# A change to a kernel

A Trainium2 kernel in raw Bass for eight cores. Each change is traced through the code before it is run; then its result is given, and at the end why.

## The inputs

From the reference program:

~~~python
kernel_name = 'mk_recurrent_d2_jaxref_1024_7e9f06'
~~~

The reference program's inputs, by name, type and shape, before any split over the cores:

~~~text
L0_attn_x: float32 [8, 4096, 1024]
L0_attn_a_param: float32 [1024]
L0_attn_w_in: float32 [8, 128, 128]
L0_attn_b_in: float32 [8, 128]
L0_attn_w_a: float32 [8, 128, 128]
L0_attn_b_a: float32 [8, 128]
L0_ffn_W1: float32 [4096, 1024]
L0_ffn_b1: float32 [4096]
L0_ffn_W2: float32 [1024, 4096]
L0_ffn_b2: float32 [1024]
L1_attn_ln_gamma: float32 [1024]
L1_attn_ln_beta: float32 [1024]
L1_attn_W_in: float32 [1024, 4232]
L1_attn_b_in: float32 [4232]
L1_attn_A_log: float32 [8]
L1_attn_D_skip: float32 [8]
L1_attn_dt_bias: float32 [8]
L1_attn_W_out: float32 [2048, 1024]
L1_attn_b_out: float32 [1024]
L1_ffn_w_gate: int32 [3072, 1024]
L1_ffn_w_up: int32 [3072, 1024]
L1_ffn_w_down: int32 [1024, 3072]
~~~

## The kernel

This version passes the check below. Parts that the changes do not touch are left out, as marked.

~~~python
import numpy as np
import concourse.bass as bass
import concourse.mybir as mybir
from concourse.bass_utils import run_bass_kernel_spmd
F32 = mybir.dt.float32
BF16 = mybir.dt.bfloat16
I32 = mybir.dt.int32
AF = mybir.ActivationFunctionType
ALU = mybir.AluOpType
AX = mybir.AxisListType
T = 4096
D = 1024
NB = 8
NC = 32
KEEP = 11264 + 192
# ... lines 16 to 18 left out
class Queue:
# ... lines 20 to 25 left out
    def due(self, toks):
        need = {}
        for sem, val in toks:
            if val > self.met.get(sem.name, 0) and val > need.get(sem.name, (None, 0))[1]:
# ... lines 30 to 33 left out
    def do(self, f, *toks, tok=True):
        self.items.append((f, self.due([t for t in toks if t is not None]), tok))
        if tok:
            self.n += 1
            return (self.sem, self.n)
        return None
    def last(self):
# ... lines 41 to 59 left out
class Prog:
    def __init__(self, nc):
# ... lines 62 to 64 left out
        self.PE = Queue(self.sem("s_pe"), False)
        self.DVE = Queue(self.sem("s_dve"), True)
        self.ACT = Queue(self.sem("s_act"), True)
        self.POOL = Queue(self.sem("s_pool"), False)
# ... lines 69 to 71 left out
    def slot(self, name):
        s = Slot(self.sem("d_" + name))
        self.slots.append(s)
        return s
    def dma(self, q, slot, out, in_, *toks):
        slot.n += 1
        sem = slot.sem
        q.do(lambda e: e.dma_start(out=out, in_=in_).then_inc(sem, 16), *toks, tok=False)
        return (sem, 16 * slot.n)
    def all_done(self):
        out = [q.last() for q in (self.PE, self.DVE, self.ACT, self.POOL)]
        return [t for t in out + [s.tok() for s in self.slots] if t is not None]
    def fence(self, queues=None):
        toks = self.all_done()
        for q in queues or (self.PE, self.DVE, self.ACT, self.POOL, self.SP):
            q.do(None, *toks, tok=False)
class Mem:
    def __init__(self, nc, at, end):
        self.nc, self.at, self.end = nc, at, end
    def get(self, name, shape, dt):
        size = int(np.prod(shape[1:])) * (2 if dt == BF16 else 4)
        at = (self.at + 31) // 32 * 32
        assert at + size <= self.end, f"{name}: {at + size - self.end} bytes too many"
        self.at = at + size
        return self.nc.alloc_sbuf_tensor_at(name, shape, dt, offset=at)
def build():
    nc = bass.Bass("TRN2", target_bir_lowering=False)
    P = Prog(nc)
    PE, DVE, ACT, POOL, SP = P.PE, P.DVE, P.ACT, P.POOL, P.SP
    def din(name, shape, dt=F32):
        return nc.dram_tensor(name, shape, dt, kind="ExternalInput").ap()
    def dmid(name, shape, dt):
        return nc.dram_tensor(name, shape, dt, kind="Internal").ap()
# ... lines 105 to 117 left out
    out = nc.dram_tensor("out", [T, D], F32, kind="ExternalOutput").ap()
    h1_d = dmid("h1", [2 * NB, 128, 32, 256], BF16)
    gt_d = dmid("gt", [NB, 8, 128, 2, 512], F32)
    x1_d = dmid("x1", [T, D], F32)
    x1T_d = dmid("x1t", [NB, 128, 8, 512], F32)
    st_d = dmid("st", [NB, 12, 128], F32)
    xn_d = dmid("xn1", [NB, 128, 8, 512], BF16)
# ... lines 125 to 132 left out
    keep = Mem(nc, base, base + KEEP)
    WB = base + KEEP
    X0 = WB + 32 * 4096
    N0 = X0 + 24 * 1024 + 32
    T0 = N0 + 16 * 1024
    S0 = T0 + 8 * 1024
    G0 = S0 + 16 * 1024
    def at(name, shape, dt, offset):
        return nc.alloc_sbuf_tensor_at(name, shape, dt, offset=offset)
    raw = [at(f"raw{k}", [128, 1024], F32, WB + 4096 * k) for k in range(32)]
    WW = at("WW", [128, 32, 2048], BF16, WB)
    WWf = at("WWf", [128, 32, 1024], F32, WB)
    Lh = [at(f"Lh{k}", [128, 1024], BF16, WB + 4096 * k) for k in range(32)]
    Hh = [at(f"Hh{k}", [128, 1024], BF16, WB + 4096 * k + 2048) for k in range(32)]
    psum = [nc.alloc_psum_tensor(f"ps{i}", [128, 512], F32) for i in range(8)]
    psbt = psum[5].bitcast(BF16)
    pf = [None] * 8
    idf = keep.get("idf", [128, 128], F32)
    idb = keep.get("idb", [128, 128], BF16)
    onesf = keep.get("onesf", [128, 128], F32)
    cons = keep.get("cons", [128, 116], F32)
    bcol, b1s, gam, bet = cons[:, 0:16], cons[:, 16:48], cons[:, 48:56], cons[:, 56:64]
    bz, dsk, cst, a_par = cons[:, 64:81], cons[:, 81:89], cons[:, 89:93], cons[:, 93:101]
    b2c = cons[:, 108:116]
    par_at = (keep.at + 31) // 32 * 32
    par = keep.get("par", [128, 64], F32)
    BCm = at("BCm", [128, 128], BF16, par_at)
    mu_all = keep.get("mu_all", [128, 32], F32)
    r_all = keep.get("r_all", [128, 32], F32)
# ... lines 162 to 180 stand in the diff
    mG = Mem(nc, G0, END)
    gw = mG.get("gw", [128, 16, 128], BF16)
    bst = mG.get("bst", [128, 4, 2, 6], F32)
    mv = mG.get("mv", [128, 4, 2], F32)
    ve = mG.get("ve", [128, 4], F32)
    rs = mG.get("rs", [128, 4], F32)
    acc = mG.get("acc", [128, 34], F32)
    thr = mG.get("thr", [128, 4], F32)
    s_c = P.slot("const")
    s_x = [P.slot(f"x{i}") for i in range(6)]
    s_w1 = [P.slot(f"w1_{i}") for i in range(32)]
    xtok = {}
    xfree = [None] * 6
    def a_load(n):
        if n < NC:
            i = n % 6
            xtok[n] = P.dma(SP, s_x[i], xt[i][:], x[n * 128:(n + 1) * 128, :], xfree[i])
    w1_tok = []
    for n in range(4):
        a_load(n)
    for k in range(32):
        fg, dc = k // 8, k % 8
        w1_tok.append(P.dma(SP, s_w1[k], raw[k][:], W1T[dc * 128:(dc + 1) * 128, fg * 1024:(fg + 1) * 1024]))
        if k == 0:
            t_c = P.dma(SP, s_c, cons[:], cons_d)
    s_gw = P.slot("gw")
    t_gw = P.dma(POOL, s_gw, gw.rearrange("p h j -> p (h j)"), gw_d)
    t = POOL.do(lambda g: g.memset(idf[:], 1.0))
    t_id = POOL.do(lambda g: g.affine_select(
        idf[:], idf[:], pattern=[[1, 128]], base=0, channel_multiplier=-1,
        compare_op=ALU.is_equal, fill=0.0), t)
    POOL.do(lambda g: g.memset(onesf[:], 1.0))
    POOL.do(lambda g: g.memset(mhalf[:], -0.5))
    t = POOL.do(lambda g: g.memset(tri[:], 1.0))
    t = POOL.do(lambda g: g.affine_select(
        tri[:], tri[:], pattern=[[1, 128]], base=0, channel_multiplier=-1,
        compare_op=ALU.is_ge, fill=0.0), t)
    t_const = POOL.do(lambda g: g.tensor_copy(idb[:], idf[:]), t_id)
# ... lines 219 to 223 left out
    def w1_sum(k):
        if k % 2:
            j = (k // 2) % 3
            t = junk_free[j] = ACT.do(lambda s: s.activation(
                hst[j].rearrange("p c f t -> p (c f t)"), raw[k][:], AF.Abs, accum_out=acc[:, k:k + 1]),
                w1_tok[k], junk_free[j])
        else:
            t = DVE.do(lambda v: v.tensor_reduce(acc[:, k:k + 1], raw[k][:], axis=AX.X, op=ALU.add,
                                                 apply_absolute_value=True), w1_tok[k])
        t_abs.append(t)
    def w_total(a0, a1, toks):
        return DVE.do(lambda v: v.tensor_reduce(acc[:, 33:34], acc[:, a0:a1], axis=AX.X, op=ALU.add), *toks)
    def w_threshold(col, bank, t):
        t = PE.do(lambda e: e.matmul(psum[bank][:, 0:1], onesf[:], acc[:, 33:34], start=True, stop=True),
                  t, t_const, pf[bank])
        t = DVE.do(lambda v: v.tensor_scalar(thr[:, col:col + 1], psum[bank][:, 0:1],
                                             0.5 / (4096 * 1024), 0.5e-8, op0=ALU.mult, op1=ALU.max), t)
# ... lines 241 to 243 left out
    def ternary(dst, src, col, *toks):
        t = DVE.do(lambda v: v.tensor_scalar(lt[:], src, thr[:, col + 1:col + 2], None, op0=ALU.is_lt),
                   lt_free[0], *toks)
        lt_free[0] = DVE.do(lambda v: v.scalar_tensor_tensor(dst, src, thr[:, col:col + 1], lt[:],
                                                             op0=ALU.is_gt, op1=ALU.subtract), t)
        return lt_free[0]
    def w1_tern(k, c0, n, H, *toks):
        src = raw[k][:, c0:c0 + n]
        t = ACT.do(lambda s: s.activation(H, src, AF.Sign, bias=thr[:, 0:1]), *toks)
        return DVE.do(lambda v: v.scalar_tensor_tensor(Lh[k][:, c0:c0 + n], src, thr[:, 0:1], H,
                                                       op0=ALU.is_gt, op1=ALU.min), t)
# ... lines 255 to 262 stand in the diff
    def a_stat(b, tt):
        n = b * 4 + tt
        i = n % 6
        for hf in range(2):
            t = DVE.do(lambda v, hf=hf: v.bn_stats(
                bst[:, tt, hf, :], xt[i][:, hf * 512:(hf + 1) * 512]), xtok[n])
        return DVE.do(lambda v: v.bn_aggr(mv[:, tt, :], bst[:, tt].rearrange("p a c -> p (a c)")), t)
    def a_rstd(t):
        t = DVE.do(lambda v: v.tensor_scalar_add(ve[:], mv[:, :, 1], EPS), t)
        return POOL.do(lambda g: g.tensor_tensor(rs[:], ve[:], mhalf[:, 0:4], op=ALU.pow), t, t_const)
    def a_apply(b, t_rs):
        for tt in range(4):
            n = b * 4 + tt
            i = n % 6
            lnx[n] = DVE.do(lambda v, tt=tt, i=i: v.tensor_scalar(
                xt[i][:], xt[i][:], mv[:, tt, 0:1], rs[:, tt:tt + 1],
                op0=ALU.subtract, op1=ALU.mult), t_rs)
    def a_trans(b, k):
        bk = 3 + k % 3
        for tt in range(4):
            n = b * 4 + tt
            t = PE.do(lambda e, tt=tt, n=n: e.transpose(
                psum[bk][:, tt * 128:(tt + 1) * 128], xt[n % 6][:, k * 128:(k + 1) * 128], idf[:]),
                pf[bk], lnx[n], t_const)
# ... lines 287 to 295 stand in the diff
                psum[6 + gi][:], gw[:, gi * 8 + k, :], xnT[b % 2][:, k, :], start=True, stop=True),
                t_gw, tr_evac[(b, k)], pf[6 + gi])
# ... lines 298 to 310 stand in the diff
    t_w1 = {}
    def a_ffn(b, ft):
        n = b * 32 + ft
        i = n % 3 if b < NB - 1 else ft % 8
        for dc in range(8):
            w = (t_w1h[(ft // 4, dc)] if ft < 8 else t_w1[(ft // 8, dc)], tr_evac[(b, dc)]) + ((pf[i],) if dc == 0 else ())
# ... lines 317 to 320 left out
        pf[i] = ACT.do(lambda s: s.activation(
            hst[j][:, :, ft % 2, :], psum[i].rearrange("p (c t) -> p c t", t=256), AF.Gelu,
            bias=b1s[:, ft:ft + 1]), t, hst_free[j])
        if ft % 2:
            f0 = ft - 1
            hst_free[j] = P.dma(SP, s_h[j], h1_d[b * 2:(b + 1) * 2, :, f0:f0 + 2, :].rearrange("c p f t -> p c (f t)"),
                                hst[j].rearrange("p c f t -> p c (f t)"), pf[i])
        if ft == 31:
            xnT_free[b % 2] = t
            h1st[b] = list(hst_free)
        if b == NB - 1 and ft in (7, 15):
            h1_free[ft // 8] = t
    s_w2 = [P.slot(f"w2{i}") for i in range(2)]
# ... lines 334 to 338 left out
    def a_w2load(n):
        if n < 64:
            f = n % 32
            w2_tok[n] = P.dma(POOL, s_w2[n % 2], wst[n % 2][:], W2T[f * 128:(f + 1) * 128, :], *w2free[n % 2])
    def a_w2():
# ... lines 344 to 353 left out
        if n < 32:
            t = DVE.do(lambda v: v.tensor_reduce(
                acc[:, f:f + 1], wst[i][:], axis=AX.X, op=ALU.add, apply_absolute_value=True), td)
# ... lines 357 to 370 left out
    t = ACT.do(lambda s: s.activation(pc(1), pc(1), AF.Exp, scale=-1.0), t)
    t = ACT.do(lambda s: s.activation(pc(1), pc(1), AF.Ln, bias=1.0), t)
    tA = ACT.do(lambda s: s.activation(cst[:, 3:4], cst[:, 2:3], AF.Exp))
    t = DVE.do(lambda v: v.scalar_tensor_tensor(pc(2), a_par, 0.0, pc(1), op0=ALU.max, op1=ALU.add), t)
    t = DVE.do(lambda v: v.tensor_scalar_add(pc(2), pc(2), 1e-3), t)
    DVE.do(lambda v: v.tensor_scalar_mul(pc(3), pc(2), -0.5), t)
    DVE.do(lambda v: v.tensor_scalar_mul(pc(4), pc(2), -1.0), t)
    t = DVE.do(lambda v: v.reciprocal(pc(7), pc(2)), t)
    DVE.do(lambda v: v.tensor_scalar(pc(5), pc(7), -2.0 * L1M, -1.0, op0=ALU.mult, op1=ALU.add), t)
    DVE.do(lambda v: v.tensor_scalar_mul(pc(6), pc(7), -2.0 * LN7), t)
# ... lines 381 to 388 stand in the diff
        if k == 5:
            t_rs = a_rstd(t_st)
        w1_sum(k)
        if k == 7:
            a_apply(0, t_rs)
            a_trans(0, 0)
        if k > 7 and k % 3 == 2:
            j = (k - 8) // 3
            if j < 7:
# ... lines 398 to 404 stand in the diff
    sgn = [at(f"sgn{i}", [128, 1024], BF16, S0 + 6144 + 2048 * i) for i in range(3)]
    sgn_free = [None] * 3
    t_w1h = {}
    for h in range(2):
        for dc in range(8):
            j = dc % 3
# ... lines 411 to 417 left out
    sv = [at("sv0", [128, 8, 512], F32, X0), at("sv1", [128, 8, 512], F32, S0)]
    gv = [at(f"gv{i}", [128, 512], F32, X0 + 16384 + 2048 * i) for i in range(2)]
    cl = [at("cl0", [128, 514], F32, X0 + 20480), at("cl1", [128, 514], F32, G0 + 2176)]
    rd = at("rd", [128, 512], F32, X0 + 22560)
    h1s = [WW[:, 8 * i:8 * i + 8, 0:1024] for i in range(2)]
    xr = [at(f"xr{i}", [128, 512], F32, T0 + 2048 * i) for i in range(3)]
    rd3 = at("rd3", [128, 512], F32, T0 + 6144)
    mG = Mem(nc, G0, END)
    wtl = mG.get("wtl", [128, 8, 136], BF16)
    gv += [at(f"gv{i}", [128, 512], F32, WB + 4096 * (26 + i)) for i in (2, 3)]
    rdl = [rd] + [at(f"rd{i}", [128, 512], F32, WB + 4096 * (29 + i)) for i in (1, 2)] + [rd3]
    s_gv = [P.slot(f"gv{i}") for i in range(4)]
    s_sv = [[P.slot(f"sv{i}_{j}") for j in range(2)] for i in range(2)]
# ... lines 431 to 433 left out
    rec_tok, scar_tok = {}, {}
# ... lines 435 to 441 left out
    def b_gvload(n):
        if n < NB * 8:
            i = gvi(n)
            gv_tok[n] = P.dma(SP, s_gv[i], gv[i][:], gt_d[n // 8, n % 8, :, 0, :], *gv_free[i], gt_tok[divmod(n, 8)])
    def b_svload(n):
        if n < NB * 8:
            b, k = divmod(n, 8)
            sv_tok[n] = P.dma(SP, s_sv[b % 2][k % 2], sv[b % 2][:, k, :], gt_d[b, k, :, 1, :],
                              *sv_free[b % 2][k // 4], *((sv_tok[n - 2],) if k > 1 else ()))
    rex = {}
    car_tok = [None] * 8
    scar = at("scar", [128, 8], F32, sst_at + 896)
    def b_recI(n):
        if n < NB * 8:
            ci_tok[n] = POOL.do(lambda g: g.tensor_copy(cl[n % 2][:, 0:2], car[:, n % 8, :]),
                                *cl_free[n % 2], car_tok[n % 8])
    def b_recA(n):
        b, k = divmod(n, 8)
        G, r, i, L = gv[gvi(n)], rdl[rdi(n)], rdi(n), cl[n % 2]
        lim = bass.AP(par[:].tensor, 48 + k, [[64, 128], [0, 512]])
        tc = DVE.do(lambda v: v.tensor_tensor_scan(
            L[:, 2:514], G[:], lim, L[:, 1:2], op0=ALU.add, op1=ALU.min), gv_tok[n], ci_tok[n])
        td = DVE.do(lambda v: v.tensor_sub(r[:], L[:, 1:513], L[:, 0:512]), tc, rd_free[i])
        car_tok[k] = POOL.do(lambda g: g.tensor_copy(car[:, k, :], L[:, 512:514]), tc)
        cl_free[n % 2] = (td, car_tok[k])
        ta = ACT.do(lambda s: s.activation(G[:], G[:], AF.Exp, scale=par[:, 32 + k:33 + k]), tc)
        tr = ACT.do(lambda s: s.activation(r[:], r[:], AF.Exp, scale=par[:, 24 + k:25 + k]), td)
        rex[n] = (ta, tr)
    def b_recM(n):
        G = gv[gvi(n)]
        ta, tr = rex[n]
        ta = ACT.do(lambda s: s.activation(G[:], G[:], AF.Ln, scale=-0.25, bias=zq[:, 1:2]), ta, t_q)
        ta = ACT.do(lambda s: s.activation(G[:], G[:], AF.Exp, scale=0.5), ta)
        rex[n] = (ta, tr)
    def b_recC(n):
        b, k = divmod(n, 8)
        G, r, i = gv[gvi(n)], rdl[rdi(n)], rdi(n)
        S = sv[b % 2][:, k, :]
        ta, tr = rex[n]
        tm = DVE.do(lambda v: v.tensor_mul(S, S, G[:]), ta, sv_tok[n])
        gv_free[gvi(n)] = (tm,)
        tm = DVE.do(lambda v: v.tensor_scalar_add(S, S, 1e-7), tm)
# ... lines 484 to 490 stand in the diff
    s_xo = [P.slot(f"xo{i}") for i in range(3)]
    xr_free = [None] * 3
    xr_tok = {}
    xo_tok = {}
    def b_load(n):
        if n < 2 * NB:
            h1_tok[n] = P.dma(SP, s_h1[n % 2], h1s[n % 2], h1_d[n].rearrange("p (a f) t -> p a (f t)", a=8),
                              h1_free[n % 2], *h1st[n // 2])
    def b_xload(g):
        if g < 2 * NC:
            xr_tok[g] = P.dma(SP, s_xr[g % 3], xr[g % 3][:], xT_d[g // 4, g % 4], xr_free[g % 3])
    def b_early(q):
        if q == 0:
            free = tuple(xfree)
            gv_free[0] = gv_free[1] = sv_free[0][0] = sv_free[0][1] = free
            rd_free[0] = xfree[(NB * 4 - 1) % 6]
            cl_free[0] = free
            cl_free[1] = (gate_tok[0],)
            rd_free[3] = thx_free[1]
            xr_free[0] = xr_free[1] = thx_free[0]
            xr_free[2] = thx_free[1]
# ... lines 512 to 533 left out
    for b in range(NB):
        nxt = b + 1 < NB
        for q in range(16):
# ... lines 537 to 543 left out
            if nxt:
# ... lines 545 to 556 left out
                if q in (3, 5, 14, 15):
                    a_load((b + 2) * 4 + (3, 5, 14, 15).index(q))
# ... lines 559 to 564 left out
    assert w2["n"] == 64
    endA = (PE.last(), DVE.last())
# ... lines 567 to 576 left out
    wn = [at(f"wn{i}", [128, 1024], BF16, N0 + 2048 * i) for i in range(8)]
    s_wr = [P.slot("winx"), P.slot("winz")]
    win_todo = [(dc, q) for q in (4, 3, 2) for dc in range(8)] + [(dc, 0) for dc in range(4)]
    win_todo += [(dc, 1) for dc in range(8)] + [(dc, 0) for dc in range(4, 8)]
    def b_winload(*toks):
        dc, q = win_todo.pop(0)
        c0 = q * 1024
        n = 136 if q == 4 else 1024
        win["t"] = P.dma(POOL, s_wr[q < 2], winp(dc, c0, n), Win[dc * 128:(dc + 1) * 128, c0:c0 + n], *endA, *toks)
        return win["t"]
    win = {}
    dn_tok = {}
    def b_down(g):
        hb, p = divmod(g, 4)
        bk = g % 6
        H = h1s[hb % 2].rearrange("p a (f t) -> p a f t", t=256)
        for e in range(2):
            fb = 2 * p + e
            for f in range(32):
                t = PE.do(lambda q, f=f, fb=fb, e=e: q.matmul(
                    psum[bk][:, e * 256:(e + 1) * 256], Hh[f][:, fb * 128:(fb + 1) * 128], H[:, f // 4, f % 4, :],
                    start=(f == 0), stop=(f == 31)),
                    h1_tok[hb], pf[bk], t_w2[f], tok=(f == 31 and e == 1))
        if p == 3:
            h1_free[hb % 2] = t
        dn_tok[g] = t
    def b_silu(g):
        p = g % 4
        bk = g % 6
        for e in range(2):
            sl = slice(e * 256, (e + 1) * 256)
            pf[bk] = ACT.do(lambda s, e=e, sl=sl: s.activation(
                psum[bk][:, sl], psum[bk][:, sl], AF.Silu, bias=b2c[:, 2 * p + e:2 * p + e + 1]), dn_tok[g])
    def b_tail(g):
        hb, p = divmod(g, 4)
        b, half = divmod(hb, 2)
        bk = g % 6
        S = sv[b % 2][:, 2 * p:2 * p + 2, half * 256:(half + 1) * 256]
        n = b * 8 + 2 * p
        tm = pf[bk] = DVE.do(lambda v: v.tensor_mul(S, S, psum[bk].rearrange("p (e t) -> p e t", e=2)),
                             pf[bk], rec_tok[n], rec_tok[n + 1], scar_tok[n], scar_tok[n + 1])
        X = xr[g % 3].rearrange("p (e t) -> p e t", e=2)
        ta = DVE.do(lambda v: v.tensor_add(X, X, S), tm, xr_tok[g])
        if half and p % 2:
# ... lines 621 to 627 stand in the diff
    zst = [at(f"zst{i}", [128, 4, 2, 128], BF16, T0 + 2048 * i) for i in range(2)]
    xst = [at(f"xst{i}", [128, 512], BF16, T0 + 4096 + 1024 * i) for i in range(2)]
    dts = at("dts", [128, 512], F32, S0)[64:72, :]
    Bf = at("Bf", [64, T], BF16, S0)
    CC = at("CC", [128, T], BF16, S0 + 8192)
    mG = Mem(nc, G0 + 2176, END)
# ... lines 634 to 640 stand in the diff
    def uTk(b, k):
# ... lines 642 to 676 stand in the diff
                                                 xq[i][:, c * 128:(c + 1) * 128], idf[:]),
                      xq_tok[j], pf[bk], tok=(c == 3))
        for c in range(4):
            td = DVE.do(lambda v, c=c: v.bn_stats(sst[:, c, k, :], psum[bk][:, c * 128:(c + 1) * 128]), t, st_prev[0])
        sst_tok[b] = td
        t = pf[bk] = ACT.do(lambda s: s.activation(xq[i][:], psum[bk][:], AF.Copy), td)
# ... lines 683 to 689 stand in the diff
        sl = slice(b * 4, (b + 1) * 4)
        t0 = DVE.do(lambda v: v.tensor_copy(st12[:, 0, :], smv[:, :, 0]), t)
        DVE.do(lambda v: v.tensor_copy(mu_all[:, sl], smv[:, :, 0]))
        DVE.do(lambda v: v.tensor_scalar_add(ssm[:, 0, :], smv[:, :, 1], EPS))
        t = DVE.do(lambda v: v.tensor_scalar(ssm[:, 1, :], smv[:, :, 1], 1.0 + EPS, EPS * EPS,
# ... lines 695 to 712 stand in the diff
        tu = DVE.do(lambda v: v.tensor_mul(U, X[:], rows[:, 2, :]), *uT_free[b % 2])
        xq_free[i] = (tu,)
        if k == 7:
            row_free[0] = (tu,)
        uT_tok[b] = ACT.do(lambda s: s.activation(U, U, AF.Identity, scale=gam[:, k:k + 1], bias=bet[:, k:k + 1]), tu)
        t = P.dma(POOL, s_xb[k % 2], xn_d[b, :, k, :], xb[k % 2][:], tx)
        xb_free[k % 2] = (t,)
        if k > 5:
            xn_tok[b] = xb_free[0] + xb_free[1]
# ... lines 722 to 725 left out
    s_bx = P.slot("bx")
# ... lines 727 to 732 left out
    for i in range(NC):
        m = 2 * i + 8
        last = i - (NC - 4)
# ... lines 736 to 738 left out
        if m + 2 < NB * 8:
# ... lines 740 to 750 left out
        if m < NB * 8:
# ... lines 752 to 755 left out
            for n in (m + 2, m + 3):
                b_svload(n)
        if i:
            b_xload(2 * i + 1)
            b_xload(2 * i + 2)
        if last == 0:
# ... lines 762 to 794 stand in the diff
    for e in range(2):
        b_silu(2 * NC - 2 + e)
    for e in range(2):
        b_tail(2 * NC - 2 + e)
    while win_todo:
        b_winload(PE.last())
    t_win = win["t"]
# ... lines 802 to 809 stand in the diff
        return tiles[3 * dc + c // 1024][:, c % 1024:c % 1024 + 128]
    gu_todo = [(half, dc, i) for half in range(2) for dc in range(8) for i in range(4)]
    s_gu = [P.slot("gu0"), P.slot("gu1")]
    t_gu = [None, None]
    def gu_load(*toks):
        half, dc, i = gu_todo.pop(0)
        src, c0, n, tile, d0 = ((wgT, 0, 1024, 0, 0), (wgT, 1024, 512, 1, 0),
                                (wuT, 0, 512, 1, 512), (wuT, 512, 1024, 2, 0))[i]
        t_gu[half] = P.dma(POOL, s_gu[half], (Hh, Lh)[half][3 * dc + tile][:, d0:d0 + n],
                           src[dc * 128:(dc + 1) * 128, half * 1536 + c0:half * 1536 + c0 + n], *toks)
# ... lines 820 to 824 left out
    s_z = [P.slot(f"z{i}") for i in range(2)]
    xst_free = [endB, endB]
    s_xs = [P.slot(f"xs{i}") for i in range(2)]
    dts_free = [endB]
    s_dt = P.slot("dt")
    dt_tok, bc_tok, btk_tok, z_tok, xs_tok = {}, {}, {}, {}, {}
    def c_small(b):
# ... lines 832 to 837 left out
        dt_tok[b] = P.dma(SP, s_dt, dt_d[b * 4:(b + 1) * 4].rearrange("c h t -> h c t"),
# ... lines 839 to 845 left out
        sl = slice(b * 512, (b + 1) * 512)
        ACT.do(lambda s: s.activation(Bf[:, sl], psum[i2][0:64, :], AF.Identity, bias=bz[0:64, 16:17]), t, *endB)
        ACT.do(lambda s: s.activation(CC[0:64, sl], psum[i2][64:128, :], AF.Identity, bias=bz[64:128, 16:17]))
        bc_tok[b] = pf[i2] = ACT.do(lambda s: s.activation(CC[64:128, sl], psum[i2][64:128, :], AF.Identity,
                                                           bias=bz[64:128, 16:17]))
# ... lines 851 to 856 left out
        pf[5] = btk_tok[b] = DVE.do(lambda v: v.tensor_copy(
            Btok[:, b * 4:(b + 1) * 4, :].rearrange("p c n -> p (c n)"), psbt[:, 0:256]), t)
    def c_z(b, ft):
# ... lines 860 to 866 left out
        pf[i] = ACT.do(lambda s: s.activation(
            zst[j][:, :, ft % 2, :], psum[i].rearrange("p (c t) -> p c t", t=128), AF.Silu,
            bias=bz[:, ft:ft + 1]), t, *z_free[j])
        if ft % 2:
            t = P.dma(SP, s_z[j], z_d[b * 4:(b + 1) * 4, :, ft - 1:ft + 1, :].rearrange("c p f t -> p c (f t)"),
# ... lines 872 to 877 left out
    def c_xs(b, tt, fb):
# ... lines 879 to 885 left out
        pf[i] = DVE.do(lambda v: v.tensor_add(xst[j][:], psum[i][:], WWf[:, 28 + fb, 0:512]),
                       t, *xst_free[j], t_bx)
        t = P.dma(SP, s_xs[j], xs_d[b * 4 + tt, :, fb * 512:(fb + 1) * 512], xst[j][:], pf[i])
# ... lines 889 to 892 left out
    def c_mid(g, bank):
        c0 = g * 16
        sl = P.slot(f"mid{g}")
        t = P.dma(SP, sl, R[0][:], dt_d[c0:c0 + 16].rearrange("c h t -> (c h) t"),
# ... lines 897 to 899 left out
        t1 = ACT.do(lambda s: s.activation(R[1][:], R[0][:], AF.Abs), t)
        t1 = ACT.do(lambda s: s.activation(R[1][:], R[1][:], AF.Exp, scale=-1.0), t1)
        t1 = ACT.do(lambda s: s.activation(R[1][:], R[1][:], AF.Ln, bias=1.0), t1)
        yield
        t = DVE.do(lambda v: v.scalar_tensor_tensor(R[0][:], R[0][:], 0.0, R[1][:], op0=ALU.max, op1=ALU.add), t1)
        t1 = DVE.do(lambda v: v.tensor_scalar(R[1][:], R[0][:], cst[:, 3:4], None, op0=ALU.mult), t, t_nA)
        zer = bass.AP(zq[:].tensor, 0, [[2, 128], [0, 128]])
        tL = DVE.do(lambda v: v.tensor_tensor_scan(R[2][:], R[1][:], zer, 0.0, op0=ALU.add, op1=ALU.add), t1)
        t_mid[("L", g)] = P.dma(SP, sl, L_d[c0:c0 + 16].rearrange("c h t -> (c h) t"), R[2][:], tL)
# ... lines 909 to 912 left out
        tw = ACT.do(lambda s: s.activation(R[1][:], R[0][:], AF.Exp, scale=-1.0, bias=R[2][:, 127:128]), tp)
        yield
        i = bank()
        PE.do(lambda e: e.transpose(psum[i][:, 0:128], R[0][:], idf[:]), tp, pf[i])
        PE.do(lambda e: e.transpose(psum[i][:, 128:256], R[1][:], idf[:]), tw)
        te = PE.do(lambda e: e.transpose(psum[i][0:1, 256:384], R[2][:, 127:128], idf[:]))
# ... lines 919 to 931 left out
    xg = [at("xg0", [128, 8, 512], BF16, X0), at("xg1", [128, 8, 512], BF16, N0)]
    Lb = [at("Lb0", [128, 8, 128], F32, X0 + 8192), at("Lb1", [128, 8, 128], F32, N0 + 8192)]
    xsc = [at("xsc0", [128, 2048], BF16, X0 + 12288), at("xsc1", [128, 2048], BF16, N0 + 12288)]
    zc = [at("zc0", [128, 16, 128], BF16, X0 + 16384), at("zc1", [128, 16, 128], BF16, T0)]
    yst = [at("yst0", [128, 16, 128], BF16, X0 + 20480), at("yst1", [128, 16, 128], BF16, T0 + 4096)]
    def hi(k):
        return WB + 4096 * k + 2048
    def lo(k):
        return WB + 4096 * k
# ... lines 941 to 952 left out
    s_sc = [[P.slot(f"sc{i}_{j}") for j in range(3)] for i in range(2)]
    sc_tok = {}
    sc_free = [[()] * 3 for _ in range(2)]
    def d_load(c):
# ... lines 957 to 959 left out
        sc_tok[c] = (
            P.dma(SP, s_sc[i][0], Lb[i][:], bass.AP(L_d.tensor, c * 1024, [[0, 128], [1, 1024]]).rearrange(
                "p (h t) -> p h t", t=128), *sc_free[i][0], t_mid[("L", c // 16)]),
            P.dma(SP, s_sc[i][1], xsc[i][:], xs_d[c], *sc_free[i][1], *xs_tok[c]),
            P.dma(SP, s_sc[i][2], zc[i][:], z_d[c], *sc_free[i][2], *z_tok[c // 4]))
# ... lines 965 to 983 left out
    def d_prep(c):
        i = c % 2
        g, cc = c // 16, c % 16
        sl = slice(c * 128, (c + 1) * 128)
        t = PE.do(lambda e: e.matmul(psum[7][:, 0:128], Bf[:, sl], CC[0:64, sl], start=True, stop=True), pf[7])
        t = pf[7] = DVE.do(lambda v: v.tensor_mul(BCm[:], psum[7][:, 0:128], tri[:]), t)
        bcb = bass.AP(BCm[:].tensor, 0, [[128, 128], [0, 8], [1, 128]])
        t = mx_free[i] = DVE.do(lambda v: v.tensor_mul(sct[:], Mx[i][:], bcb), t, mx_tok[c], sct_free[0])
        t1 = DVE.do(lambda v: v.tensor_add(sct[:], sct[:], DI[:]), t)
        for e in range(2):
            ccb = bass.AP(CC[:].tensor, 64 * e * T + c * 128, [[T, 64], [0, 4], [1, 128]])
            t2 = el_free[0] = DVE.do(lambda v, e=e, ccb=ccb: v.tensor_mul(
                Cx[64 * e:64 * e + 64, :, e, :], eL[64 * e:64 * e + 64], ccb), el_tok[c], cx_free[0], t_st0)
        btb = bass.AP(Btok[:].tensor, c * 64, [[NC * 64, 128], [0, 8], [1, 64]])
        wtb = bass.AP(wsT[g][:].tensor, cc * 8, [[128, 128], [1, 8], [0, 64]])
        t3 = DVE.do(lambda v: v.tensor_mul(Bw[:], btb, wtb), bw_free[0], btk_tok[c // 4])
        ready[c] = (t1, t2, t3)
# ... lines 1001 to 1003 left out
    s_y = [P.slot(f"y{i}") for i in range(2)]
    yt, y_tok = {}, {}
    def d_ypair(c, j):
        i = c % 2
        bk = 4 + j % 2
        X = xsc[i]
        for hf in range(2):
            PE.do(lambda q, hf=hf: q.matmul(
                psum[bk][:, hf * 256:(hf + 1) * 256], stb[:, j * 256 + hf * 128:j * 256 + (hf + 1) * 128],
                Cx[:, j].rearrange("p e t -> p (e t)"), start=True, stop=False),
                ready[c][1], stb_tok[0], pf[bk], tok=False)
            for e in range(2):
                h = 2 * j + e
                t = PE.do(lambda q, h=h, hf=hf, e=e: q.matmul(
                    psum[bk][:, hf * 256 + e * 128:hf * 256 + (e + 1) * 128],
# ... lines 1019 to 1022 left out
        pf[bk] = DVE.do(lambda v: v.tensor_mul(
            by_head(yst[i]), psum[bk].rearrange("p (f e t) -> p f e t", f=2, e=2), by_head(zc[i])),
            t, sc_tok[c][2], *yst_free[i])
        yt[c] = t
        if j == 3:
            cx_free[0] = sct_free[0] = t
            sc_free[i][2] = (pf[bk],)
            y_tok[c] = P.dma(POOL, s_y[i], y_d[c], yst[i][:], pf[bk])
            yst_free[i] = (y_tok[c],)
    def d_state(c, q):
# ... lines 1033 to 1040 left out
        for j in (2 * q, 2 * q + 1):
            S = stf[q][:, (j % 2) * 256:(j % 2 + 1) * 256]
            pf[6] = DVE.do(lambda v, j=j, S=S: v.scalar_tensor_tensor(
                S, S, decS[:, c, j:j + 1], psum[6][:, (j % 2) * 256:(j % 2 + 1) * 256],
                op0=ALU.mult, op1=ALU.add), t, t_mid[c // 16])
# ... lines 1046 to 1050 left out
    s_xg = [P.slot(f"xg{i}") for i in range(2)]
    xg_tok, xg_free = {}, [(), ()]
    def g_load(n):
        if n < 2 * NB:
            b = n % NB
            xg_tok[n] = P.dma(SP, s_xg[n % 2], xg[n % 2].rearrange("p k t -> p (k t)"),
                              xn_d[b].rearrange("p k t -> p (k t)"), *xg_free[n % 2], *xn_tok[b])
# ... lines 1058 to 1073 stand in the diff
            if q < 16:
                c_xs(b, q // 4, q % 4)
            else:
                c_z(b, q - 16)
            if q == 1:
                c_btok(b)
            if b == NB - 1:
                if q == 0:
                    free = row_free[0] + xb_free[0] + xb_free[1] + uT_free[0]
                    xg_free[0] = free
                    sc_free[0] = [free] * 3
# ... lines 1085 to 1090 stand in the diff
                    d_prep(0)
            if b == 4 and q % 5 == 2 and q < 30:
                if q == 2:
                    mid = c_mid(0, c_bank)
                next(mid)
    assert gu_todo[0][0] == 1
    endC = (PE.last(), DVE.last(), ACT.last()) + z_tok[NB - 1] + xs_tok[NC - 1]
    xg_free[1] = (PE.last(),)
    sc_free[1] = [endC] * 3
    yst_free[1] = endC
    s_wd = P.slot("wd")
    s_wo = P.slot("wo")
    wd = Hh[0:24]
    wo = [Lh[k] for k in (28, 29, 30, 31)]
    wo.append(at("wo_g", [128, 1024], BF16, G0))
    wo.append(at("wo_x", [128, 1024], BF16, X0 + 6144))
# ... lines 1107 to 1111 left out
    s_hg = [P.slot(f"hg{i}") for i in range(3)]
    hg_tok = {}
    gcnt = [0]
    def g_ft(p, b, ft):
        n = p * NB + b
# ... lines 1117 to 1124 left out
        pf[i] = ts = ACT.do(lambda s: s.activation(sg[i][:], psum[i][:], AF.Silu, scale=1.0 / 127.0),
# ... lines 1126 to 1132 left out
        if ft % 2:
            f0 = p * 12 + ft - 1
            t2 = P.dma(POOL, s_hg[j], hg_d[b * 4:(b + 1) * 4, :, f0:f0 + 2, :].rearrange("c p f t -> p c (f t)"),
                       hgs[j].rearrange("p c f t -> p c (f t)"), pf[2 + i])
            hgs_free[j] = (t2,)
# ... lines 1138 to 1140 left out
    hl = [at(f"hl{i}", [128, 24, 128], BF16, o) for i, o in enumerate((X0, X0 + 8192, N0 + 8192))]
    yl = [at(f"yl{i}", [128, 16, 128], BF16, o) for i, o in enumerate((X0 + 16384, X0 + 20480, T0))]
    xl = [at(f"xl{i}", [128, 1024], F32, o) for i, o in enumerate((S0, S0 + 4096, T0 + 4096))]
    bo = at("bo", [128, 1024], F32, S0 + 8192)
    sx = [at(f"sx{i}", [128, 512], F32, S0 + 12288 + 2048 * i) for i in range(2)]
    gx = [at(f"gx{i}", [128, 512], F32, N0 + 2048 * i) for i in range(2)]
    s_e = [[P.slot(f"e{i}_{j}") for j in range(4)] for i in range(3)]
    e_tok = {}
    e_free = [[()] * 3 for _ in range(3)]
    def e_loady(n):
        e_tok[(0, n)] = P.dma(SP, s_e[n % 3][0], yl[n % 3][:], y_d[n], *e_free[n % 3][0], y_tok[n])
    def e_loadh(n):
        e_tok[(1, n)] = P.dma(SP, s_e[n % 3][1], hl[n % 3][:], hg_d[n], *e_free[n % 3][1],
                              *hg_tok[n // 4], *hg_tok[NB + n // 4])
    def e_loadx(n):
        e_tok[(2, n)] = P.dma(SP, s_e[n % 3][2], xl[n % 3][:], x1_d[n * 128:(n + 1) * 128, :], *e_free[n % 3][2],
                              *x1_tok[n // 4])
    def wo_load(*toks):
        f = wo_todo.pop(0)
        wot["t"] = P.dma(POOL, s_wo, wo[f][:], Wo[f * 128:(f + 1) * 128, :], *toks)
    wot = {}
    d_load(1)
    for n in range(2 * NB):
        p, b = n // NB, n % NB
        g_load(n + 1)
        if n == 2 * NB - 1:
            e_free[0][1] = xg_free[0]
            e_loadh(0)
        for q in range(2):
# ... lines 1170 to 1192 left out
            if n < 4:
                for _ in range(4):
                    gu_load(*endC[:1])
            elif n < 7 and len(wo_todo) > 11:
                wo_load(endC[0], endC[1])
            elif NB <= n < NB + 4:
                for _ in range(3):
                    fd = wd_todo.pop(0)
                    t_wd = P.dma(POOL, s_wd, wd[fd][:], wdT[fd * 128:(fd + 1) * 128, :], *endP)
            if c == NC - 2:
# ... lines 1203 to 1209 left out
                s_bo = P.slot("bo")
                t_bo = P.dma(SP, s_bo, bo[:], bass.AP(bo_r.tensor, 0, [[0, 128], [1, 1024]]), *e_free[0][2])
# ... lines 1212 to 1215 left out
        if n == NB - 1:
            endP = (PE.last(),)
    while wo_todo:
        wo_load(PE.last())
# ... lines 1220 to 1233 left out
    def e_down(n, hf):
# ... lines 1235 to 1237 left out
        sl = slice(hf * 512, (hf + 1) * 512)
        for f in range(24):
            td = PE.do(lambda e, f=f: e.matmul(psum[bd][:], hl[i][:, f, :], wd[f][:, sl],
# ... lines 1241 to 1245 left out
    def e_out(n, hf):
# ... lines 1247 to 1249 left out
        sl = slice(hf * 512, (hf + 1) * 512)
        for f in range(16):
            to = PE.do(lambda e, f=f: e.matmul(psum[bo_][:], yl[i][:, f, :], wo[f][:, sl],
# ... lines 1253 to 1257 left out
        X = xl[i][:, sl]
        t = DVE.do(lambda v: v.tensor_scalar(sx[k][:], X, mu_all[:, n:n + 1], r_all[:, n:n + 1],
                                             op0=ALU.subtract, op1=ALU.mult), e_tok[(2, n)], *sx_free[k])
        t = DVE.do(lambda v: v.tensor_add(sx[k][:], sx[k][:], bo[:, sl]), t, t_bo)
        t = pf[bo_] = DVE.do(lambda v: v.tensor_add(sx[k][:], sx[k][:], psum[bo_][:]), t, to)
        tg = pf[bd] = ACT.do(lambda s: s.activation(gx[k][:], psum[bd][:], AF.Silu,
                                                    scale=1.0 / (127.0 * 127.0)), ed_tok[g], *gx_free[k])
# ... lines 1265 to 1283 left out
    with nc.Block() as block:
        @block.gpsimd
        def _(e):
            POOL.play(e)
        @block.sync
        def _(e):
            SP.play(e)
        @block.tensor
        def _(e):
            PE.play(e)
        @block.vector
        def _(e):
            DVE.play(e)
        @block.scalar
        def _(e):
# ... lines 1299 to 1332 left out
~~~

## The check

Each version is built for the chip and then run in the instruction-level simulator with its race detector on. The run must end, and the outputs must be finite and agree with the reference within bounds. A version can fail by a data race, a semaphore race, a deadlock, NaN or inf, wrong values, a read of memory that it has not written, or a refusal by the build. The simulator fills memory that was never written with NaN and refuses most reads of bytes that still belong to an earlier tile.

## Change 1, to the kernel above

~~~diff
--- before.py
+++ after.py
@@ -162,19 +162,23 @@
     mhalf = keep.get("mhalf", [128, 8], F32)
     zq = keep.get("zq", [128, 2], F32)
     car = keep.get("car", [128, 8, 2], F32)
+    btok_at = (keep.at + 31) // 32 * 32
     Btok = keep.get("Btok", [128, NC, 64], BF16)
+    ws_at = (keep.at + 31) // 32 * 32
     wsT, LpT, sst_at = [], [], 0
     for i in range(2):
         sst_at = (keep.at + 31) // 32 * 32
         wsT.append(keep.get(f"wsT{i}", [128, 128], F32))
         LpT.append(keep.get(f"LpT{i}", [128, 128], F32))
     decS = keep.get("decS", [128, NC, 4], F32)
+    di_at = (keep.at + 31) // 32 * 32
     DI = keep.get("DI", [128, 8, 128], BF16)
     tri = keep.get("tri", [128, 128], BF16)
     xt = [at(f"xt{i}", [128, 1024], F32, X0 + 4096 * i) for i in range(6)]
     xnT = [at(f"xnT{i}", [128, 8, 512], BF16, N0 + 8192 * i) for i in range(2)]
-    thx = [at(f"thx{i}", [128, 2, 512], F32, o)
-           for i, o in enumerate((T0, T0 + 4096, X0 + 16384, X0 + 20480))]
+    thx = [at(f"thx{i}", [128, 2, 512], F32, T0 + 4096 * i) for i in range(2)]
+    thx0 = [at(f"thx0_{i}", [128, 2, 512], F32, o) for i, o in enumerate((
+        X0 + 16384, X0 + 20480, N0 + 8192, N0 + 12288, btok_at, ws_at))] + thx
     hst = [at(f"hst{i}", [128, 2, 2, 256], BF16, S0 + 2048 * i) for i in range(3)]
     wst = [at(f"wst{i}", [128, 1024], F32, S0 + 6144 + 4096 * i) for i in range(2)]
     lt = at("lt", [128, 1024], BF16, S0 + 14336)
@@ -255,8 +259,8 @@
     lnx = {}
     xnT_free = [None, None]
     tr_evac = {}
-    thx_free = [None] * 4
-    s_gt = [P.slot(f"gt{i}") for i in range(4)]
+    thx_free = [None] * 2
+    s_gt = [P.slot(f"gt{i}") for i in range(8)]
     gate_tok = {}
     gt_tok = {}
     h1st = {}
@@ -287,9 +291,10 @@
             if k == 7:
                 xfree[n % 6] = t
         tr_evac[(b, k)] = ACT.do(lambda s: s.activation(xnT[b % 2][:, k, :], psum[bk][:], AF.Copy),
-                                 t, xnT_free[b % 2])
+                                 t, xnT_free[b % 2], *(xn1_free if b == 1 else ()))
     def a_gates(b, k):
-        j = k % 2 if b else k % 4
+        j = k % 2
+        G, fr = (thx[j], thx_free[j]) if b else (thx0[k], None)
         bk = 3 + k % 3
         for gi in (1, 0):
             gate_tok[gi] = PE.do(lambda e, gi=gi: e.matmul(
@@ -298,13 +303,17 @@
         th = {}
         for gi in (1, 0):
             th[gi] = pf[6 + gi] = ACT.do(lambda s, gi=gi: s.activation(
-                thx[j][:, 1 - gi, :], psum[6 + gi][:], AF.Tanh, scale=0.5,
-                bias=bcol[:, 8 * gi + k:8 * gi + k + 1]), gate_tok[gi], thx_free[j], t_par)
-        t1 = DVE.do(lambda v: v.tensor_scalar(thx[j][:, 0, :], thx[j][:, 0, :],
+                G[:, 1 - gi, :], psum[6 + gi][:], AF.Tanh, scale=0.5,
+                bias=bcol[:, 8 * gi + k:8 * gi + k + 1]), gate_tok[gi], fr, t_par)
+        t1 = DVE.do(lambda v: v.tensor_scalar(G[:, 0, :], G[:, 0, :],
                                               par[:, 40 + k:41 + k], 1.0, op0=ALU.max, op1=ALU.add), th[1], t_par)
         t2 = pf[bk] = DVE.do(lambda v: v.scalar_tensor_tensor(
-            thx[j][:, 1, :], thx[j][:, 1, :], 1.0, psum[bk][:], op0=ALU.add, op1=ALU.mult), th[0])
-        thx_free[j] = gt_tok[(b, k)] = P.dma(POOL, s_gt[j], gt_d[b, k], thx[j][:], t1, t2)
+            G[:, 1, :], G[:, 1, :], 1.0, psum[bk][:], op0=ALU.add, op1=ALU.mult), th[0])
+        if b:
+            thx_free[j] = gt_tok[(b, k)] = P.dma(POOL, s_gt[j], gt_d[b, k], G[:], t1, t2)
+        else:
+            gt0[k] = (t1, t2)
+    gt0 = {}
     h1_free = [None, None]
     hst_free = [None] * 3
     s_h = [P.slot(f"h{i}") for i in range(3)]
@@ -381,8 +390,6 @@
     t_nA = DVE.do(lambda v: v.tensor_scalar_mul(cst[:, 3:4], cst[:, 3:4], -1.0), tA)
     t_bdt = DVE.do(lambda v: v.tensor_add(cst[:, 0:1], cst[:, 0:1], cst[:, 1:2]))
     t_par = DVE.do(lambda v: v.tensor_scalar_mul(bcol, bcol, 0.5))
-    for h in range(8):
-        DVE.do(lambda v, h=h: v.tensor_scalar_mul(DI[:, h, :], idf[:], dsk[:, h:h + 1]), t_const)
     for k in range(2, 32):
         if k < 6:
             t_st = a_stat(0, k - 2)
@@ -398,7 +405,11 @@
                 a_trans(0, j + 1)
             a_gates(0, j)
     hst_free = list(junk_free)
-    xfree[4], xfree[5] = thx_free[2:]
+    for k in range(8):
+        gt_tok[(0, k)] = P.dma(POOL, s_gt[(k + 2) % 8], gt_d[0, k], thx0[k][:], *gt0[k], w1_tok[31])
+    xfree[4], xfree[5] = gt_tok[(0, 0)], gt_tok[(0, 1)]
+    xn1_free = (gt_tok[(0, 2)], gt_tok[(0, 3)])
+    thx_free = [gt_tok[(0, 6)], gt_tok[(0, 7)]]
     for n in range(4, 8):
         a_load(n)
     t_thr1 = w_threshold(0, 7, w_total(0, 32, t_abs))
@@ -484,7 +495,8 @@
         init = 0.0 if b == 0 else scar[:, k:k + 1]
         rec_tok[n] = rd_free[i] = DVE.do(lambda v: v.tensor_tensor_scan(
             S, r[:], S, init, op0=ALU.mult, op1=ALU.add), tm, tr, scar_tok.get(n - 8))
-        scar_tok[n] = POOL.do(lambda g: g.tensor_copy(scar[:, k:k + 1], S[:, 511:512]), rec_tok[n])
+        scar_tok[n] = POOL.do(lambda g: g.tensor_copy(scar[:, k:k + 1], S[:, 511:512]), rec_tok[n],
+                              gt_tok[(0, 5)])
     s_h1 = [P.slot(f"h1l{i}") for i in range(2)]
     h1_tok = {}
     s_xr = [P.slot(f"xr{i}") for i in range(3)]
@@ -621,7 +633,8 @@
             sv_free[b % 2][p // 2] = (ta,)
         xr_free[g % 3] = xo_tok[g] = P.dma(POOL, s_xo[g % 3], x1T_d[b, :, 2 * p:2 * p + 2, half * 256:(half + 1) * 256],
                                            X, ta)
-    xq = [at(f"xq{i}", [128, 512], F32, o) for i, o in enumerate((X0, X0 + 2048, X0 + 4096, X0 + 6144, T0 + 6144))]
+    xq = [at(f"xq{i}", [128, 512], F32, o) for i, o in enumerate(
+        (X0, X0 + 2048, X0 + 4096, X0 + 6144, T0 + 6144, *(WB + 4096 * k for k in range(24, 28))))]
     rows = at("rows", [128, 3, 512], F32, X0 + 8192)
     xb = [at(f"xb{i}", [128, 512], BF16, X0 + 14336 + 1024 * i) for i in range(2)]
     uT0 = at("uT0", [128, 8, 512], BF16, X0 + 16384)
@@ -634,7 +647,7 @@
     R = [mG.get(f"R{i}", [128, 128], F32) for i in range(3)]
     Bw = mG.get("Bw", [128, 8, 64], BF16)
     sst = at("sst", [128, 4, 8, 6], F32, sst_at)
-    srow = at("srow", [12, 128], F32, G0 + 2176 + 1536)
+    srow = at("srow", [12, 128], F32, di_at)
     smv = at("smv", [128, 4, 2], F32, sst_at + 768)
     ssm = at("ssm", [128, 2, 4], F32, sst_at + 800)
     st12 = at("st12", [128, 3, 4], F32, sst_at + 832)
@@ -642,35 +655,40 @@
         if b % 2 == 0:
             return uT0[:, k, :]
         return Lh[8 + k // 2][:, (k % 2) * 512:(k % 2) * 512 + 512]
-    s_xq = [P.slot(f"xq{i}") for i in range(5)]
-    s_xw = [P.slot(f"xw{i}") for i in range(5)]
+    lnq = [("s", b, k, 5 + (b * 8 + k) % 4) for b in range(2) for k in range(8)]
+    lnq += [("a", 0, k, k % 4) for k in range(8)]
+    for b in range(NB):
+        if b + 2 < NB:
+            lnq += [("s", b + 2, k) for k in range(8)]
+        if b + 1 < NB:
+            lnq += [("a", b + 1, k) for k in range(8)]
+    lnq = [e if len(e) == 4 else e + ((n - 24) % 5,) for n, e in enumerate(lnq)]
+    s_xq = [P.slot(f"xq{i}") for i in range(9)]
+    s_xw = [P.slot(f"xw{i}") for i in range(9)]
     s_xb = [P.slot(f"xb{i}") for i in range(2)]
     s_row = [P.slot("row0"), P.slot("row1")]
-    xq_free = [()] * 5
+    xq_free = [()] * 9
     xq_tok = {}
     xq_n = [0, 0]
-    x1_tok, xn_tok, row_tok = {}, {}, {}
+    x1_tok, xn_tok, row_tok, st_tok = {}, {}, {}, {}
     row_free, st_prev = [()], [None]
     xb_free = [(), ()]
     sst_tok = {}
     uT_tok = {}
     uT_free = [(), ()]
-    def xqi(j):
-        return j % 4 if j < 16 else j % 5
     def c_load():
         j = xq_n[0]
-        if j >= 16 * NB:
+        if j >= len(lnq):
             return
         xq_n[0] += 1
-        b, k = j // 16, j % 8
-        i = xqi(j)
+        _, b, k, i = lnq[j]
         xq_tok[j] = P.dma(POOL, s_xq[i], xq[i][:], x1T_d[b, :, k, :], *xq_free[i],
                           *(xo_tok[b * 8 + h * 4 + k // 2] for h in range(2)))
-    def c_stat(b, k):
+    def c_stat():
         j = xq_n[1]
         xq_n[1] += 1
-        assert j % 16 == k and j // 16 == b
-        i = xqi(j)
+        kind, b, k, i = lnq[j]
+        assert kind == "s"
         bk = 6 + k % 2
         for c in range(4):
             t = PE.do(lambda e, c=c: e.transpose(psum[bk][:, c * 128:(c + 1) * 128],
@@ -683,7 +701,7 @@
         xq_free[i] = (P.dma(POOL, s_xw[i], x1_d[b * 512:(b + 1) * 512, k * 128:(k + 1) * 128].rearrange(
             "(c p) f -> p c f", p=128), xq[i].rearrange("p (c f) -> p c f", f=128), t),)
         x1_tok[b] = x1_tok.get(b, ()) + xq_free[i]
-    def c_rows(b, *toks):
+    def c_rowa(b):
         for c in range(4):
             t = DVE.do(lambda v, c=c: v.bn_aggr(smv[:, c, :], sst[:, c].rearrange("p a c -> p (a c)")), sst_tok[b])
         st_prev[0] = t
@@ -695,18 +713,23 @@
                                              op0=ALU.mult, op1=ALU.add))
         t = POOL.do(lambda g: g.tensor_tensor(st12[:, 1:3, :].rearrange("p a c -> p (a c)"),
                                               ssm.rearrange("p a c -> p (a c)"), mhalf[:], op=ALU.pow), t)
+        return t0, t
+    def c_rowb(b, t0, t):
+        sl = slice(b * 4, (b + 1) * 4)
         DVE.do(lambda v: v.tensor_copy(r_all[:, sl], st12[:, 1, :]), t)
         t = PE.do(lambda e: e.transpose(psum[7][0:12, 0:128], st12.rearrange("p a c -> p (a c)"), idf[:]),
                   t, t0, pf[7])
-        t = pf[7] = DVE.do(lambda v: v.tensor_copy(srow[:], psum[7][0:12, 0:128]), t, row_tok.get(b - 1), *toks)
-        t = P.dma(POOL, s_row[0], st_d[b], srow[:], t)
+        t = pf[7] = DVE.do(lambda v: v.tensor_copy(srow[:], psum[7][0:12, 0:128]), t, st_tok.get(b - 1),
+                           gt_tok[(0, 5)])
+        st_tok[b] = P.dma(POOL, s_row[0], st_d[b], srow[:], t)
+    def c_rowl(b):
         row_tok[b] = P.dma(POOL, s_row[1], rows.rearrange("p a t -> p (a t)"),
-                           bass.AP(st_d.tensor, b * 1536, [[0, 128], [1, 1536]]), t, *row_free[0])
-    def c_app(b, k):
+                           bass.AP(st_d.tensor, b * 1536, [[0, 128], [1, 1536]]), st_tok[b], *row_free[0])
+    def c_app():
         j = xq_n[1]
         xq_n[1] += 1
-        assert j % 16 == 8 + k and j // 16 == b
-        i = xqi(j)
+        kind, b, k, i = lnq[j]
+        assert kind == "a"
         X, U = xq[i], uTk(b, k)
         t = DVE.do(lambda v: v.tensor_sub(X[:], X[:], rows[:, 0, :]), xq_tok[j], row_tok[b])
         tx = DVE.do(lambda v: v.tensor_mul(xb[k % 2][:], X[:], rows[:, 1, :]), t, *xb_free[k % 2])
@@ -762,33 +785,33 @@
             free = sv_free[0][0] + sv_free[0][1] + (rec_tok[NB * 8 - 1],)
             xq_free[0:4] = [free] * 4
             row_free[0] = xb_free[0] = xb_free[1] = uT_free[0] = free
+            c_rowl(0)
             for _ in range(4):
                 c_load()
             t_bx = P.dma(SP, s_bx, WWf[:, 28:32, 0:512], bass.AP(binx.tensor, 0, [[0, 128], [512, 4], [1, 512]]),
                          rec_tok[NB * 8 - 1])
-        for e in range(2):
-            b_down(2 * i + e)
-            if last == 0 and e == 1:
-                for k in range(4):
-                    c_stat(0, k)
-                for k in range(4):
-                    c_load()
-            if last == 1 and e == 1:
-                for k in range(4, 8):
-                    c_stat(0, k)
-            if last == 2 and e == 0:
-                c_rows(0, scar_tok[NB * 8 - 1], car_tok[7])
-                for k in range(4):
-                    c_load()
-            if last == 3:
-                for k in range(4 * e, 4 * e + 4):
-                    c_app(0, k)
-                    if e == 0:
-                        c_load()
-        if last < 0 and len(win_todo) > 12:
+        if 6 <= i < 9:
+            c_load()
+        b_down(2 * i)
+        if 9 <= i < 25:
+            c_stat()
+            if i < 22:
+                c_load()
+        if i in (17, 25):
+            ln_t = c_rowa((i - 17) // 8)
+        if i in (18, 26):
+            c_rowb((i - 18) // 8, *ln_t)
+        if last > 0:
+            for _ in range((3, 3, 2)[last - 1]):
+                c_app()
+                c_load()
+        b_down(2 * i + 1)
+        if last < 0 and len(win_todo) > 16:
             t = b_winload()
             if len(win_todo) == 16:
                 t_winx = t
+        elif i >= 26 and len(win_todo) > 12:
+            b_winload(*(xq_free[5] + xq_free[6] + xq_free[7] + xq_free[8]))
         if last >= 2:
             for _ in range(4):
                 b_winload(dn_tok[2 * (NC - 2) - 1])
@@ -802,8 +825,7 @@
     endB = (PE.last(), DVE.last(), ACT.last()) + tuple(xr_free)
     xq_free[4] = endB
     uT_free[1] = endB
-    for _ in range(5):
-        c_load()
+    c_rowl(1)
     def gu(half, which, dc, ft):
         c = which * 1536 + ft * 128
         tiles = (Hh, Lh)[half]
@@ -1058,16 +1080,19 @@
     for b in range(NB):
         c_small(b)
         for q in range(32):
-            if b + 1 < NB:
-                if q in (0, 1, 2, 3, 4, 9, 10, 11):
-                    c_stat(b + 1, (0, 1, 2, 3, 4, 9, 10, 11).index(q))
-                if q in (5, 6, 7, 8, 9, 13, 14, 15):
-                    c_load()
-                if q == 12:
-                    c_rows(b + 1)
-                if q in (20, 21, 23, 24, 26, 27, 29, 30):
-                    c_app(b + 1, (20, 21, 23, 24, 26, 27, 29, 30).index(q))
-                    c_load()
+            if q % 2 == 0 and (b + 2 < NB if q < 16 else b + 1 < NB):
+                if q < 16:
+                    c_stat()
+                else:
+                    c_app()
+                c_load()
+            if b + 2 < NB:
+                if q == 18:
+                    ln_t = c_rowa(b + 2)
+                if q == 22:
+                    c_rowb(b + 2, *ln_t)
+                if q == 31:
+                    c_rowl(b + 2)
             if b < 2 and q % 2 == 0 or b == 0 and q < 16:
                 if gu_todo and gu_todo[0][0] == 0:
                     gu_load(endB[0])
@@ -1085,6 +1110,10 @@
                     yst_free[0] = free
                     d_load(0)
                     g_load(0)
+                if q == 4:
+                    for h in range(8):
+                        t_di = DVE.do(lambda v, h=h: v.tensor_scalar_mul(DI[:, h, :], idf[:], dsk[:, h:h + 1]),
+                                      t_const, st_tok[NB - 1])
                 if q == 8:
                     d_decay(0)
                 if q == 16:
~~~

### Trace

1. Hunks in order.
 - Allocation: `thx0`, eight [128,2,512] F32 tiles (4096 bytes each) over X0+16384, X0+20480, N0+8192, N0+12288, `btok_at`, `ws_at` and the two `thx`; `thx` shrinks to two.
 - `s_gt` grows to 8 and `thx_free` shrinks to 2.
 - `a_trans` gains `xn1_free` for b == 1; `a_gates` stores batch 0 without a DMA and records `gt0`.
 - The early `DI` writes go; the eight batch 0 stores are issued after the k loop, behind `w1_tok[31]`.
 - The `scar` copy waits for `gt_tok[(0, 5)]`.
 - `xq` grows to 9; `srow` moves to `di_at`; the list `lnq` drives loads, stats and applies; `c_rows` splits into `c_rowa`, `c_rowb`, `c_rowl`.
 - Phase B: stats at i = 9..24, `c_rowa` at 17 and 25, `c_rowb` at 18 and 26, applies at 29..31, later win loads. Phase C is rescheduled, and `DI` is written at b = 7, q = 4.

2. Bytes under `thx0[4]` and `thx0[5]`. `Btok` is 32*64*2 = 4096, exactly one tile. From `ws_at`: four 512-byte tiles, `decS` 512, `DI` 2048, total 4608. A 4096-byte tile therefore ends 1536 bytes into `DI` and stops short of `tri`. The names `thx0_0`.. do not clash with `thx0`.

3. Are all eight `gt0[k]` set before the store loop? Gates run at k = 8, 11, .., 29, so j = 0..7: yes. Slot (k+2)%8 puts k = 6, 7 on slots 0 and 1, which batches 1 and up reuse through `thx_free = [gt_tok[(0, 6)], gt_tok[(0, 7)]]`. ACT waits on that before refilling the tile, and the next DMA waits on t1 and t2, so increments on one slot stay ordered.

4. Who overwrites the borrowed memory? `xt[4]` and `xt[5]` are guarded by `xfree[4], xfree[5] = gt_tok[(0, 0)], gt_tok[(0, 1)]`. `xnT[1]` is guarded by `xn1_free`, evaluated only for b == 1, after its assignment. `scar` has its new POOL wait. For `Btok` and `sst` the writer is DVE, which in `b_recA` waited for `gv_tok[4]` and `gv_tok[5]`; `b_gvload` waits for the matching `gt_tok`. These close.

5. `DI` moved late: does `d_prep` read it before it is written? The writes sit at q == 4, before the printed `d_prep(0)`. The reader waits for `t`, a later DVE count than any `DI` write, so the semaphore value covers them. `srow` sits at `di_at`, and the writes wait for `st_tok[NB - 1]`, set at b = 5, q = 22. Closed.

6. Load bookkeeping by hand. Loads at i = 6, 7, 8 are j = 0..2; those at i = 9..21 are j = 3..15. At i = 10, stat j = 1 runs and load j = 4 returns to slot 5, freed by stat 0. The last, j = 15 at i = 21, needs `xo_tok[11]` and `xo_tok[15]`, from tails long queued. At i = 28 loads j = 16..19 take slots 0..3. Applies at 29, 30, 31 consume 3+3+2 = 8 and load j = 20..27; j = 24 lands in slot 0 after apply j = 20 freed it. Phase C's first load, j = 28, uses slot 4 behind endB. The list has 128 entries, as many as are consumed.

7. The new `xq` tiles 5..8 are the low halves of rows 24..27. `h1s` covers rows 0..15, `gv` 28 and 29, `rd` 30 and 31. PE's phase A reads precede `xo_tok` through the down matmul and the tail. Win loads: 24 at i = 0..23 leave 16, so `t_winx` is set. Four more at i = 26..29 wait on `xq_free[5..8]`, final after stat j = 15 at i = 24. `winp` is left out, so its rows cannot be checked.

8. Is the single `sst` buffer read before the next batch writes it? `lnq` begins with eight entries of b = 0, then eight of b = 1. Stats run at i = 9 (j = 0) through i = 16 (j = 7, b = 0, k = 7). At i = 17 the condition `9 <= i < 25` still holds, so `c_stat()` consumes j = 8, which is b = 1, k = 0. Only below it stands `if i in (17, 25): ln_t = c_rowa((i - 17) // 8)`, with argument 0.

9. So at i = 17 DVE is given four `bn_stats(sst[:, c, 0, :], ...)` for batch 1, with `st_prev[0]` still None, and directly after them `bn_aggr(smv[:, c, :], sst[:, c]...)` for batch 0. The aggregate spans all eight k, including the k = 0 entries just replaced.

10. Does any wait order these? `c_rowa(0)` waits for `sst_tok[0]`, the count from j = 7. The new writes' token went into `sst_tok[1]`. Nothing makes `bn_aggr` wait for j = 8's `bn_stats`, although it reads their bytes. The Trainium skill's Vector engine page says the drain between DVE instructions does not make a same-engine read-after-write safe and that a semaphore is needed (it measured that one intervening op also hides the staleness). The kernel agrees: `ternary` waits on `lt_free[0]` and `c_stat` on `st_prev[0]`, both DVE after DVE. What the queue's `True` flag does lies in left-out lines, so an automatic wait cannot be excluded.

11. If program order holds regardless, batch 0's mean and variance take 128 of 1024 features from other tokens. `mu_all`, `r_all` and the rows for 512 tokens are then off by roughly one or two percent: finite but wrong. At i = 25 no stat runs, so batch 1's aggregate is right; in phase C `c_rowa` at q = 18 follows the stats of q = 0..14 and precedes the next batch's.

12. PSUM: down matmuls use banks g % 6, stats 6 and 7, each behind `pf[bk]`; `c_rowb` takes bank 7 behind `pf[7]`. `c_rowl(0)` follows `st_tok[0]` from i = 18, and `c_rowl(1)` follows the k == 7 apply that frees `rows`. About a dozen semaphores are added.

13. Weighing: the certain fault is the stat of j = 8 placed ahead of batch 0's aggregate. Its first symptom should be an unordered DVE write and read of `sst`, reported as a data race before outputs are compared. Should the detector accept DVE order, wrong values for batch 0 would follow, perhaps small enough to slip under loose bounds. The forecast is a data race.

Verdict before the run: it fails with a data race (chance of passing: 10 in 100).

### Result

The version failed with a data race.

~~~text
RaceCondition: Single-core race (core 0)
READ(sst_241) without proper synchronization with prior op WRITE(sst_241) which is DVE instruction #766, but this READ is only synchronized with DVE instructions through #764.
Prior Instruction I-22213 : DVE BNStats wait:S[s_pe]>=686 out=[dt.float32@sst_241_set:[[192, 128], [1, 6]]] in=[dt.float32@ps6_set:[[512, 128], [1, 128]]]  update:S[s_dve]++1
Current Instruction I-22217 : DVE BNStatsAggregate out=[dt.float32@smv_243_set:[[8, 128], [1, 2]]] in=[dt.float32@sst_241_set:[[192, 128], [1, 48]]]  update:S[s_dve]++1
~~~

## Trying a fix

Steps 8 to 10 found this. DVE instruction #766 is the last `bn_stats` of j = 8 into `sst`; the batch 0 `bn_aggr` reads it, synchronized only through #764. `c_rowa(0)` must precede that stat, whose wait on `st_prev[0]` then protects the single buffer.

~~~diff
--- before.py
+++ after.py
@@ -794,10 +794,10 @@
             c_load()
         b_down(2 * i)
+        if i in (17, 25):
+            ln_t = c_rowa((i - 17) // 8)
         if 9 <= i < 25:
             c_stat()
             if i < 22:
                 c_load()
-        if i in (17, 25):
-            ln_t = c_rowa((i - 17) // 8)
         if i in (18, 26):
             c_rowb((i - 18) // 8, *ln_t)
~~~

At i = 17 the aggregate now waits for `sst_tok[0]` and sets `st_prev[0]`; the stat of j = 8 waits for it before rewriting `sst`. At i = 25 no stat runs, and phase C already has this order. No tile, semaphore or load count changes. A second fault may still hide in the late `DI` writes or the left-out `winp` rows, but the printed waits close, so a pass is likely. Chance of passing: 85 in 100.

The patched version passed the check.

The pass confirms that the moved lines end the reported race. It cures the fault: batch 0 is aggregated before batch 1 writes, and no stat or load is given up. No other printed place has the slip. "#766 is the last `bn_stats` of j = 8" is false: it carries the wait on `s_pe`, and the first `bn_aggr` follows it by four instruction numbers (I-22213, I-22217), so it is the first of the four. The patched version was not run on a chip, and the pass does not prove each other hunk alone.

## Why change 1 failed

The rule that decides the case, from the message and the Trainium skill's Vector engine page: on DVE a same-engine read after write needs a semaphore wait or an explicit drain. Program order on DVE does not supply it, and a wait on the wrong batch's token does not either.

In the original kernel `c_rows(0, ...)` came before any batch 1 stat, which was issued only in phase C and waited for `st_prev[0]`.

A chip would be harmed: issued in this order, batch 0's mean and variance take a k = 0 block from other tokens. A wait on the batch 1 stat alone would end the race but keep those wrong values; the aggregate has to come first.

The trace in hindsight. Steps 8 to 10 decided it, and they hold. The result settles step 10's doubt over the left-out `Queue` lines: the `True` flag added no wait that ordered this pair. Step 11's "roughly one or two percent" is an estimate, not run; its wrong values are the same fault's other face. Step 7 left `winp` unseen; the patched version keeps those win loads and passes in the simulator.

To carry over. When a software pipeline starts the next batch's statistics earlier, check at the boundary iteration that the single statistics buffer is aggregated before the next batch's first write, and that this write is ordered after the aggregate, as the wait on `st_prev[0]` does here.
